# A change to a kernel

A Trainium2 kernel in Tile. Each change is traced through the code before it is run; then its result is given, and at the end why.

## The inputs

From the reference program:

~~~python
kernel_name = 'mk_pixart_seq_d4_seqx_r4_32abc5'
~~~

The reference program's inputs, by name, type and shape:

~~~text
x: float32 [16, 256, 256]
cond_1024: float32 [16, 256]
ctx_1024: float32 [16, 77, 256]
mask_BxS2_bf1: bool [16, 77]
mask_SxS_bk0: bool [256, 256]
L0_xcond_adaLN_W: float32 [256, 2304]
L0_xcond_adaLN_b: float32 [2304]
L0_xcond_norm1_w: float32 [256]
L0_xcond_qkv_W: float32 [256, 768]
L0_xcond_attn_out_W: float32 [256, 256]
L0_xcond_normc_w: float32 [256]
L0_xcond_cq_W: float32 [256, 256]
L0_xcond_ck_W: float32 [256, 256]
L0_xcond_cv_W: float32 [256, 256]
L0_xcond_co_W: float32 [256, 256]
L0_xcond_norm2_w: float32 [256]
L0_xcond_mlp_W1: float32 [256, 1024]
L0_xcond_mlp_b1: float32 [1024]
L0_xcond_mlp_W2: float32 [1024, 256]
L0_xcond_mlp_b2: float32 [256]
L1_xcond_Wq: float32 [256, 256]
L1_xcond_bq: float32 [256]
L1_xcond_Wkv: float32 [256, 512]
L1_xcond_bkv: float32 [512]
L1_xcond_Wp: float32 [256, 256]
L1_xcond_bp: float32 [256]
L1_xcond_Wss_q: float32 [256, 512]
L1_xcond_bss_q: float32 [512]
L1_xcond_Wss_kv: float32 [256, 512]
L1_xcond_bss_kv: float32 [512]
L2_xcond_W_mod: float32 [256, 1536]
L2_xcond_b_mod: float32 [1536]
L2_xcond_W_qkv: float32 [256, 768]
L2_xcond_b_qkv: float32 [768]
L2_xcond_W_proj: float32 [256, 256]
L2_xcond_b_proj: float32 [256]
L2_xcond_W_qc: float32 [256, 256]
L2_xcond_b_qc: float32 [256]
L2_xcond_W_kvc: float32 [256, 512]
L2_xcond_b_kvc: float32 [512]
L2_xcond_W_cproj: float32 [256, 256]
L2_xcond_b_cproj: float32 [256]
L2_xcond_W_mlp1: float32 [256, 1024]
L2_xcond_b_mlp1: float32 [1024]
L2_xcond_W_mlp2: float32 [1024, 256]
L2_xcond_b_mlp2: float32 [256]
L3_xcond_ln1_w: float32 [512, 256]
L3_xcond_ln1_b: float32 [512]
L3_xcond_ln2_w: float32 [512, 256]
L3_xcond_ln2_b: float32 [512]
L3_xcond_ln3_w: float32 [512, 256]
L3_xcond_ln3_b: float32 [512]
L3_xcond_qkv_w: float32 [768, 256]
L3_xcond_sa_out_w: float32 [256, 256]
L3_xcond_q_w: float32 [256, 256]
L3_xcond_k_w: float32 [256, 256]
L3_xcond_v_w: float32 [256, 256]
L3_xcond_ca_out_w: float32 [256, 256]
L3_xcond_ffn_w1: float32 [1024, 256]
L3_xcond_ffn_b1: float32 [1024]
L3_xcond_ffn_w2: float32 [256, 1024]
L3_xcond_ffn_b2: float32 [256]
~~~

## The kernel

This version passes the check below.

~~~python
from contextlib import ExitStack
import numpy as np
import concourse.bass as bass
import concourse.tile as tile
from concourse import mybir
from concourse.masks import make_identity
from concourse._compat import with_exitstack
F32 = mybir.dt.float32
U8 = mybir.dt.uint8
AF = mybir.ActivationFunctionType
ALU = mybir.AluOpType
AX = mybir.AxisListType
B, N, D, H, HD, LC, FF = 16, 256, 256, 16, 16, 77, 1024
P = 128
NT = N // P
NC = D // P
NF = FF // P
CT = B * LC
FLT_MAX = float(np.finfo(np.float32).max)
SCALE = 0.25
TW = 128 * 4
BLOCKS = {
    "a": [("q", 256), ("qr", 256), ("k", 256), ("kr", 256), ("v", 256), ("o", 256),
          ("cq", 256), ("ck", 256), ("cv", 256), ("co", 256)],
    "b": [("w1", 1024), ("w2", 1024)],
    "c": [("xq", 256), ("xk", 256), ("xv", 256), ("xo", 256),
          ("q", 256), ("k", 256), ("v", 256), ("o", 256),
          ("cq", 256), ("ck", 256), ("cv", 256), ("co", 256)],
    "d": [("w1", 1024), ("w2", 1024)],
    "e": [("q", 256), ("qr", 256), ("k", 256), ("kr", 256), ("v", 256), ("o", 256),
          ("cq", 256), ("cqr", 256), ("ck", 256), ("ckr", 256), ("cv", 256), ("co", 256)],
    "f": [("w1", 1024), ("w2", 1024)],
}
WMAX = 2 * 256 * 12
VECS = [("head", 8),
        ("m0a", 4), ("m0x", 4), ("m0m", 4), ("m1q", 4), ("m1k", 4),
        ("m2a", 4), ("m2m", 4), ("m3a", 4), ("m3x", 4), ("m3m", 4),
        ("n0a", 2), ("n0x", 2), ("n0m", 2),
        ("b1_0", 8), ("b1_2", 8), ("b1_3", 8),
        ("bq1", 2), ("bk1", 2), ("bq2", 2), ("bk2", 2), ("bqc2", 2), ("bkc2", 2)]
VOFF, _o = {}, 0
for _n, _c in VECS:
    VOFF[_n] = _o
    _o += _c
NV = _o
ROWS = ["g0a", "g0x", "g0m", "g2a", "g2m", "mlp0", "p1", "p2", "cp2", "mlp2", "mlp3", "v1", "v2", "vc2"]
ROW = {n: i for i, n in enumerate(ROWS)}
GATES = {"g0a": 0, "g0x": 1, "g0m": 2, "g2a": 3, "g2m": 4}
@with_exitstack
def pixart_kernel(ctx: ExitStack, tc: tile.TileContext, x, cond_t, ctx_in, mask_c, mask_s, tables, vecs, rows,
                  mod0, mod1, mod2, mod3, wa, wb, wc, wd, we, wf, out):
    nc = tc.nc
    PSUM = bass.MemoryType.PSUM
    BF16 = mybir.dt.bfloat16
    BIG = float(2.0 ** 120)
    const = ctx.enter_context(tc.tile_pool(name="const", bufs=1))
    wpool = ctx.enter_context(tc.tile_pool(name="weights", bufs=1))
    cpool = ctx.enter_context(tc.tile_pool(name="ctxT", bufs=2))
    work = ctx.enter_context(tc.tile_pool(name="work", bufs=2))
    small = ctx.enter_context(tc.tile_pool(name="small", bufs=4))
    ps_s = ctx.enter_context(tc.tile_pool(name="ps_s", bufs=2, space=PSUM))
    ps_e = ctx.enter_context(tc.tile_pool(name="ps_e", bufs=2, space=PSUM))
    ps_v = ctx.enter_context(tc.tile_pool(name="ps_v", bufs=1, space=PSUM))
    ps_m = ctx.enter_context(tc.tile_pool(name="ps_m", bufs=2, space=PSUM))
    ident = const.tile([P, P], F32, name="ident")
    make_identity(nc, ident)
    identb = const.tile([P, P], BF16, name="identb")
    nc.vector.tensor_copy(identb, ident)
    nhalf = const.tile([P, NT], F32, name="nhalf")
    nc.gpsimd.memset(nhalf, -0.5)
    onesb = const.tile([P, P], BF16, name="onesb")
    nc.gpsimd.memset(onesb, 1.0)
    condT = const.tile([P, NC, B], F32, name="condT")
    nc.sync.dma_start(condT, cond_t)
    vec = const.tile([P, NV], F32, name="vec")
    nc.sync.dma_start(vec, vecs)
    row = const.tile([B, D], F32, name="row")
    nc.sync.dma_start(row, rows)
    x_sb = const.tile([P, B, NT, D], F32, name="x_sb")
    mb = const.tile([P, NT, N], BF16, name="mb")
    mbT = const.tile([P, NT, N], BF16, name="mbT")
    kbm = const.tile([P, B, LC], BF16, name="kbm")
    kbT = const.tile([P, B], F32, name="kbT")
    tab = const.tile([P, 4, N], F32, name="tab")
    cos_k, sin_k, cos_q, sin_q = (tab[:, i, :] for i in range(4))
    scondT = const.tile([P, NC, B], F32, name="scondT")
    grow = const.tile([B, len(GATES), D], F32, name="grow")
    def vcol(name, i=0):
        return vec[:, VOFF[name] + i:VOFF[name] + i + 1]
    def pick(j, n):
        return ident[0:B, j:j + 1].to_broadcast([B, n])
    ident_x = ident.rearrange("p (r x) -> p x r", x=32)
    par = const.tile([P, 2], F32, name="par")
    spot = const.tile([P, 2], F32, name="spot")
    for p in range(2):
        nc.vector.tensor_reduce(par[:, p:p + 1], ident_x[:, HD * p:HD * p + HD, :], AX.XY, ALU.add)
        nc.vector.tensor_reduce(spot[:, p:p + 1], ident_x[:, HD * (1 - p), :], AX.X, ALU.add)
    open_ = const.tile([P, 2], F32, name="open_")
    nc.vector.tensor_scalar(open_, spot, -1.0, 1.0, ALU.mult, ALU.add)
    openq = const.tile([P, 2], F32, name="openq")
    nc.vector.tensor_scalar_mul(openq, open_, SCALE)
    hot = const.tile([P, 4, 32], F32, name="hot")
    nc.gpsimd.memset(hot, 0.0)
    for j in range(4):
        nc.gpsimd.memset(hot[:, j, j:j + 1], 1.0)
    mxs = []
    for j in range(3):
        m = const.tile([P, NT, 2, P], F32, name=f"mxt{j}")
        nc.gpsimd.memset(m, 0.0)
        mxs.append(m)
    qbias, kbias = {}, {}
    for n in ("bq1", "bq2", "bqc2"):
        t = const.tile([P, 2, NC], F32, name=f"qb_{n}")
        for p in range(2):
            nc.vector.tensor_scalar(t[:, p, :], vec[:, VOFF[n]:VOFF[n] + NC], openq[:, p:p + 1], None, ALU.mult)
        qbias[n] = t
    for n in ("bk1", "bk2", "bkc2"):
        t = const.tile([P, 2, NC], F32, name=f"kb_{n}")
        for p in range(2):
            nc.vector.tensor_scalar(t[:, p, :], vec[:, VOFF[n]:VOFF[n] + NC], par[:, p:p + 1], spot[:, p:p + 1],
                                    ALU.mult, ALU.add)
        kbias[n] = t
    def load_weights(src, block):
        tag = "wm" if len(BLOCKS[block]) == 2 else "wa"
        w = wpool.tile([P, 2 * 2048 if tag == "wm" else WMAX], F32, tag=tag, name=f"w_{block}")
        nc.sync.dma_start(w[:, 0:src.shape[1]], src)
        views, off = {}, 0
        for name, cols in BLOCKS[block]:
            if name == "w2":
                views[name] = w[:, off:off + NF * D].rearrange("p (c n) -> p c n", n=D)
                off += NF * D
            else:
                views[name] = w[:, off:off + NC * cols].rearrange("p (c n) -> p c n", n=cols)
                off += NC * cols
        return views
    mods = {}
    def modulation(name, src, col, width, shift_at, scale_at, c_t, bias, norm=None, gate=None):
        w = work.tile([P, NC, 768], F32, tag="wmod", bufs=1, name=f"wmod_{name}")
        nc.sync.dma_start(w[:, :, 0:width], src[:, :, col:col + width])
        ps = ps_m.tile([P, TW], F32, tag="m", name=f"psmod_{name}")
        ps4 = ps[:, 0:4 * B].rearrange("p (s b) -> p s b", b=B)
        for s, at in enumerate((shift_at, scale_at)):
            for c in range(NC):
                for k in range(NC):
                    nc.tensor.matmul(ps4[:, 2 * s + c, :], lhsT=w[:, k, at + c * P:at + (c + 1) * P], rhs=c_t[:, k, :],
                                     start=(k == 0), stop=(k == NC - 1))
        m = const.tile([P, 4, B], F32, name=f"mod_{name}")
        v = vec[:, VOFF[bias]:VOFF[bias] + 4].unsqueeze(2).to_broadcast([P, 4, B])
        nc.vector.tensor_tensor(m, ps4, v, ALU.add)
        if norm is None:
            nc.vector.tensor_scalar_add(m[:, 2:4, :], m[:, 2:4, :], 1.0)
        else:
            for c in range(NC):
                nc.vector.tensor_scalar(m[:, 2 + c, :], m[:, 2 + c, :], 1.0, vcol(norm, c), ALU.add, ALU.mult)
        mods[name] = m
        if gate is not None:
            pg = ps_m.tile([P, TW], F32, tag="m", name=f"psgate_{name}")
            nc.tensor.matmul(pg[0:B, 0:D], lhsT=pick(ROW[gate], B), rhs=row, start=True, stop=False)
            for k in range(NC):
                nc.tensor.matmul(pg[0:B, 0:D], lhsT=c_t[:, k, :], rhs=w[:, k, 512:768], start=False, stop=(k == NC - 1))
            nc.vector.tensor_copy(grow[:, GATES[gate], :], pg[0:B, 0:D])
    def norm_stats(src, parts, n, eps_list, name):
        st = small.tile([P, n, 6], F32, tag="st", name=f"st_{name}")
        mv = small.tile([P, n, 2], F32, tag="mv", name=f"mv_{name}")
        for t in range(n):
            nc.vector.bn_stats(st[0:parts, t, :], src[0:parts, t, :])
            nc.vector.bn_aggr(mv[0:parts, t, :], st[0:parts, t, :])
        rstds = []
        for i, eps in enumerate(eps_list):
            r = small.tile([P, n], F32, tag=f"rstd{i}", name=f"rstd{i}_{name}")
            nc.gpsimd.tensor_scalar_add(r[0:parts], mv[0:parts, :, 1], eps)
            nc.gpsimd.tensor_tensor(r[0:parts], r[0:parts], nhalf[0:parts, 0:n], ALU.pow)
            rstds.append(r)
        return mv, rstds
    def norm_steps(s, b, eps, mod, name):
        def stats():
            s["mv"], (s["rstd"],) = norm_stats(x_sb[:, b], P, NT, [eps], name)
        def scale():
            xn = work.tile([P, NT, D], F32, tag="xn", name=f"xn_{name}")
            for t in range(NT):
                nc.vector.tensor_scalar(xn[:, t, :], x_sb[:, b, t, :], s["mv"][:, t, 0:1], s["rstd"][:, t:t + 1],
                                        ALU.subtract, ALU.mult)
            s["xn"] = xn
        def turn():
            pt = ps_m.tile([P, NC, N], F32, tag="m", name=f"pt_{name}")
            for c in range(NC):
                for t in range(NT):
                    nc.tensor.transpose(pt[:, c, t * P:(t + 1) * P], s["xn"][:, t, c * P:(c + 1) * P], ident)
            xT = work.tile([P, NC, N], F32, tag="xT", name=f"xT_{name}")
            if mod is None:
                nc.scalar.copy(xT, pt)
            else:
                for c in range(NC):
                    nc.scalar.activation(xT[:, c, :], pt[:, c, :], AF.Identity,
                                         scale=mod[:, 2 + c, b:b + 1], bias=mod[:, c, b:b + 1])
            s["xT"] = xT
        return [stats, scale, turn]
    def context_T(names, epss):
        tiles = [cpool.tile([P, NC, CT], F32, tag="ctxT", name=f"ctxT_{n}") for n in names]
        for j in range(0, CT, P):
            rows_n = min(P, CT - j)
            c_in = work.tile([P, 1, D], F32, tag="cin", name=f"cin_{names[0]}_{j}")
            nc.sync.dma_start(c_in[0:rows_n, 0, :], ctx_in[j:j + rows_n, :])
            normed = [e for e in epss if e is not None]
            if normed:
                mv, rstds = norm_stats(c_in, rows_n, 1, normed, f"c{names[0]}_{j}")
            for i, eps in enumerate(epss):
                if eps is None:
                    src = c_in
                else:
                    src = work.tile([P, 1, D], F32, tag="cn", name=f"cn_{names[i]}_{j}")
                    nc.vector.tensor_scalar(src[0:rows_n, 0, :], c_in[0:rows_n, 0, :], mv[0:rows_n, 0, 0:1],
                                            rstds[normed.index(eps)][0:rows_n, 0:1], ALU.subtract, ALU.mult)
                pt = ps_m.tile([P, TW], F32, tag="m", name=f"ptc_{names[i]}_{j}")
                pt3 = pt[:, 0:NC * P].rearrange("p (c q) -> p c q", c=NC)
                for c in range(NC):
                    nc.tensor.transpose(pt3[:, c, 0:rows_n], src[0:rows_n, 0, c * P:(c + 1) * P],
                                        ident[0:rows_n, 0:rows_n])
                nc.scalar.copy(tiles[i][:, :, j:j + rows_n], pt3[:, :, 0:rows_n])
        return tiles
    def project_T(dst, w, xT, n):
        for g in range(NC):
            for k in range(NC):
                nc.tensor.matmul(dst[:, g, :], lhsT=w[:, k, g * P:(g + 1) * P], rhs=xT[:, k, :],
                                 start=(k == 0), stop=(k == NC - 1))
    def turned_part(w, xT, n, half, table, tag, name):
        ps = ps_m.tile([P, TW], F32, tag="m", name=f"ps{tag}_{name}")
        p3 = ps[:, 0:NC * n].rearrange("p (c n) -> p c n", n=n)
        project_T(p3, w, xT, n)
        reps = NC * (n // half)
        t = work.tile([P, reps, half], F32, tag=f"rope{tag}", bufs=1, name=f"r{tag}_{name}")
        nc.vector.tensor_tensor(t, ps[:, 0:NC * n].rearrange("p (u n) -> p u n", n=half),
                                table[:, 0:half].unsqueeze(1).to_broadcast([P, reps, half]), ALU.mult)
        return t.rearrange("p u n -> p (u n)")
    def query_steps(s, w, wr, bias, half, name):
        def new():
            s["qS"] = work.tile([P, NC, 2, N], F32, tag="qS", name=f"qS_{name}")
            return s["qS"]
        def plain():
            qS = new()
            ps = ps_m.tile([P, NC, N], F32, tag="m", name=f"psq_{name}")
            project_T(ps, w, s["xT"], N)
            if bias is None:
                for p in range(2):
                    nc.scalar.activation(qS[:, :, p, :], ps, AF.Copy, scale=openq[:, p:p + 1])
            else:
                for g in range(NC):
                    for p in range(2):
                        nc.scalar.activation(qS[:, g, p, :], ps[:, g, :], AF.Identity, scale=openq[:, p:p + 1],
                                             bias=qbias[bias][:, p, g:g + 1])
        def part1():
            s["r1"] = turned_part(w, s["xT"], N, half, cos_q, "1", f"q{name}")
        def part2():
            r2 = turned_part(wr, s["xT"], N, half, sin_q, "2", f"q{name}")
            q1 = work.tile([P, NC, N], F32, tag="q1", name=f"q1_{name}")
            nc.gpsimd.tensor_add(q1.rearrange("p c n -> p (c n)"), s["r1"], r2)
            qS = new()
            for p in range(2):
                nc.vector.tensor_scalar(qS[:, :, p, :], q1, open_[:, p:p + 1], None, ALU.mult)
        return [plain] if wr is None else [part1, part2]
    def key_steps(s, w, wr, src, n, bias, half, name):
        def plain():
            ps = ps_m.tile([P, TW], F32, tag="m", name=f"psk_{name}")
            p3 = ps[:, 0:NC * n].rearrange("p (c n) -> p c n", n=n)
            project_T(p3, w, src(), n)
            kz = s["kz"] = work.tile([P, NC, 2, n], F32, tag="kz", name=f"kz_{name}")
            if bias is None:
                for p in range(2):
                    nc.scalar.activation(kz[:, :, p, :], p3, AF.Identity, scale=par[:, p:p + 1],
                                         bias=spot[:, p:p + 1])
            else:
                for g in range(NC):
                    for p in range(2):
                        nc.scalar.activation(kz[:, g, p, :], p3[:, g, :], AF.Identity, scale=par[:, p:p + 1],
                                             bias=kbias[bias][:, p, g:g + 1])
        def part1():
            s["r1"] = turned_part(w, src(), n, half, cos_k, "1", f"k{name}")
        def part2():
            r2 = turned_part(wr, src(), n, half, sin_k, "2", f"k{name}")
            k1 = work.tile([P, NC, n], F32, tag="q1", name=f"k1_{name}")
            nc.gpsimd.tensor_add(k1.rearrange("p c n -> p (c n)"), s["r1"], r2)
            kz = s["kz"] = work.tile([P, NC, 2, n], F32, tag="kz", name=f"kz_{name}")
            for p in range(2):
                nc.vector.tensor_scalar(kz[:, :, p, :], k1, par[:, p:p + 1], spot[:, p:p + 1], ALU.mult, ALU.add)
        return [plain] if wr is None else [part1, part2]
    def value_steps(s, w, src, n, bias, name):
        def plain():
            nk = (n + P - 1) // P
            rows_n = min(n, P)
            v = work.tile([P, nk, H // 2, 3, HD], F32, tag="v", name=f"v_{name}")
            vf = v[0:rows_n].rearrange("p t h z w -> p (t h) z w")
            nc.gpsimd.memset(vf[:, :, 1, :], 0.0)
            ps = ps_m.tile([P, TW], F32, tag="m", name=f"psv_{name}")
            xT = src()
            for t in range(nk):
                o = ps[0:rows_n, t * D:(t + 1) * D]
                if bias is not None:
                    nc.tensor.matmul(o, lhsT=pick(ROW[bias], rows_n), rhs=row, start=True, stop=False)
                for k in range(NC):
                    nc.tensor.matmul(o, lhsT=xT[:, k, t * P:t * P + rows_n], rhs=w[:, k, :],
                                     start=(k == 0 and bias is None), stop=(k == NC - 1))
            nc.scalar.copy(vf[:, :, 0:3:2, :],
                           ps[0:rows_n, 0:nk * D].rearrange("p (h z w) -> p h z w", z=2, w=HD))
            s["v"] = v.rearrange("p t h z w -> p t h (z w)")
        return [plain]
    def residual_steps(s, b, lhsT, w, nk, bias, gate, name, parts=1):
        def part(i):
            if i == 0:
                s["po"] = ps_m.tile([P, NT, D], F32, tag="m", name=f"po_{name}")
            seq = [(t, k) for t in range(NT) for k in range(nk)]
            n = len(seq) // parts
            for t, k in seq[i * n:(i + 1) * n]:
                if k == 0 and bias is not None:
                    nc.tensor.matmul(s["po"][:, t, :], lhsT=pick(ROW[bias], P), rhs=row, start=True, stop=False)
                nc.tensor.matmul(s["po"][:, t, :], lhsT=lhsT(k, t), rhs=w[:, k, :],
                                 start=(k == 0 and bias is None), stop=(k == nk - 1))
        def gate_row():
            pg = ps_m.tile([P, TW], F32, tag="m", name=f"pg_{name}")
            nc.tensor.matmul(pg[:, 0:D], lhsT=pick(b, P), rhs=grow[:, GATES[gate], :], start=True, stop=True)
            s["gb"] = work.tile([P, 1, D], F32, tag="gb", name=f"gb_{name}")
            nc.scalar.copy(s["gb"][:, 0, :], pg[:, 0:D])
        def add():
            if gate is None:
                nc.vector.tensor_tensor(x_sb[:, b], x_sb[:, b], s["po"], ALU.add)
                return
            tmp = work.tile([P, NT, D], F32, tag="tmp", bufs=1, name=f"tmp_{name}")
            nc.vector.tensor_tensor(tmp, s["po"], s["gb"].to_broadcast([P, NT, D]), ALU.mult)
            nc.gpsimd.tensor_add(x_sb[:, b].rearrange("p t d -> p (t d)"), x_sb[:, b].rearrange("p t d -> p (t d)"),
                                 tmp.rearrange("p t d -> p (t d)"))
        steps = [(lambda i=i: part(i)) for i in range(parts)] + [add]
        return steps if gate is None else [gate_row] + steps
    def max_step(s, g, t, r, masked, name):
        def run():
            ps = ps_s.tile([P, 2, N], F32, tag="s", name=f"s_{name}")
            R = slice(32 * r, 32 * r + 32)
            if masked:
                nc.tensor.matmul(ps, lhsT=identb, rhs=mb[:, t, :].unsqueeze(1).to_broadcast([P, 2, N]),
                                 start=True, stop=False)
            for p in range(2):
                nc.tensor.matmul(ps[:, p, :], lhsT=s["qS"][R, g, p, t * P:(t + 1) * P], rhs=s["kz"][R, g, p, :],
                                 start=not masked, stop=not masked or p == 1)
            m = s["mx", g].rearrange("q t p c -> q t (p c)")
            at = HD + 32 * r
            nc.vector.tensor_reduce(m[:, t, at:at + P - HD + 1:P - HD], ps, AX.X, ALU.max, negate=True)
        return run
    def max_step_cross(s, g, r, b, masked, name):
        def run():
            full = ps_s.tile([P, TW], F32, tag="s", name=f"s_{name}")
            ps = full[:, 0:4 * LC].rearrange("p (u k) -> p u k", k=LC)
            R = slice(32 * r, 32 * r + 32)
            if masked:
                nc.tensor.matmul(ps, lhsT=onesb[32 * r:32 * r + 1, :],
                                 rhs=kbm[32 * r:32 * r + 1, b, :].unsqueeze(1).to_broadcast([1, 4, LC]),
                                 start=True, stop=False)
            for t in range(NT):
                for p in range(2):
                    nc.tensor.matmul(ps[:, 2 * t + p, :], lhsT=s["qS"][R, g, p, t * P:(t + 1) * P],
                                     rhs=s["kz"][R, g, p, :], start=not masked,
                                     stop=not masked or (t == NT - 1 and p == 1))
            m = s["mx", g].rearrange("q t p c -> q t (p c)")
            at = HD + 32 * r
            nc.vector.tensor_reduce(m[:, :, at:at + P - HD + 1:P - HD],
                                    ps.rearrange("q (t p) k -> q t p k", p=2), AX.X, ALU.max, negate=True)
        return run
    turn_no = [0]
    def max_begin(s, g):
        def run():
            s["mx", g] = mxs[turn_no[0] % len(mxs)]
            turn_no[0] += 1
        return run
    def max_turn(s, g, name):
        def run():
            pt = ps_m.tile([P, 2, N], F32, tag="m", name=f"mt_{name}")
            for p in range(2):
                for t in range(NT):
                    nc.tensor.transpose(pt[:, p, t * P:(t + 1) * P], s["mx", g][:, t, p, :], ident)
            qx = s["qx", g] = work.tile([P, 2, N], F32, tag="qx", bufs=3, name=f"qx_{name}")
            nc.vector.tensor_tensor(qx, s["qS"][:, g], pt, ALU.add)
        return run
    def exp_step(s, g, kc, r, n, masked, b, name):
        def run():
            ps = ps_e.tile([P, 2, N], F32, tag="e", name=f"se_{name}")
            R = slice(32 * r, 32 * r + 32)
            rows_n = min(n, P)
            whole = masked and n == N
            if whole:
                nc.tensor.matmul(ps, lhsT=identb, rhs=mbT[:, kc, :].unsqueeze(1).to_broadcast([P, 2, N]),
                                 start=True, stop=False)
            for p in range(2):
                nc.tensor.matmul(ps[0:rows_n, p, :], lhsT=s["kz"][R, g, p, kc * P:kc * P + rows_n],
                                 rhs=s["qx", g][R, p, :], start=not whole, stop=not whole or p == 1)
            e = s["e", g, kc, r] = work.tile([P, 2, N], F32, tag="e", bufs=9, name=f"e_{name}")
            if masked and n != N:
                nc.scalar.activation(e[0:rows_n], ps[0:rows_n], AF.Exp, bias=kbT[0:rows_n, b:b + 1])
            else:
                nc.scalar.activation(e[0:rows_n], ps[0:rows_n], AF.Exp)
        return run
    def weigh_step(s, g, kc, n, name):
        def run():
            nk = (n + P - 1) // P
            rows_n = min(n, P)
            if g == 0 and kc == 0:
                s["av"] = ps_v.tile([P, NC, N], F32, tag="av", name=f"av_{name}")
                s["sm"] = ps_v.tile([P, N], F32, tag="sm", name=f"sm_{name}")
            for p in range(2):
                for r in range(4):
                    nc.tensor.matmul(s["av"][32 * r:32 * r + 32, g, :],
                                     lhsT=s["v"][0:rows_n, kc, 4 * g + r, HD * p:HD * p + 32],
                                     rhs=s["e", g, kc, r][0:rows_n, p, :],
                                     start=(p == 0 and kc == 0), stop=(p == 1 and kc == nk - 1))
                for r in range(4):
                    nc.tensor.matmul(s["sm"][32 * r:32 * r + 32, :], lhsT=hot[0:rows_n, 2 * g + p, :],
                                     rhs=s["e", g, kc, r][0:rows_n, p, :],
                                     start=(g == 0 and p == 0 and kc == 0),
                                     stop=(g == NC - 1 and p == 1 and kc == nk - 1))
        return run
    def divide_steps(s, name):
        def take():
            s["avs"] = work.tile([P, NC, N], F32, tag="avs", bufs=1, name=f"avs_{name}")
            nc.scalar.copy(s["avs"], s["av"])
            s["sms"] = work.tile([P, N], F32, tag="sms", bufs=1, name=f"sms_{name}")
            nc.scalar.copy(s["sms"], s["sm"])
        def turn():
            pt = ps_m.tile([P, NT, P], F32, tag="m", name=f"st_{name}")
            for t in range(NT):
                nc.tensor.transpose(pt[:, t, :], s["sms"][:, t * P:(t + 1) * P], ident)
            rec = s["rec"] = small.tile([P, NT, NC, 8], F32, tag="rec", bufs=2, name=f"rec_{name}")
            for t in range(NT):
                nc.vector.reciprocal(rec[:, t].rearrange("q g (r p) -> q r g p", p=2),
                                     pt[:, t, :].rearrange("q (r x) -> q r x", x=32)[:, :, 0:4]
                                     .rearrange("q r (g p) -> q r g p", p=2))
            s["rx"] = work.tile([P, NT, NC, P], F32, tag="rx", bufs=1, name=f"rx_{name}")
            nc.vector.tensor_copy(s["rx"].rearrange("q t g (h w) -> q (t g h) w", w=HD),
                                  rec.rearrange("q t g h -> q (t g h)").unsqueeze(2)
                                  .to_broadcast([P, NT * NC * 8, HD]))
        def spread():
            pr = ps_m.tile([P, NC, N], F32, tag="m", name=f"pr_{name}")
            for g in range(NC):
                for t in range(NT):
                    nc.tensor.transpose(pr[:, g, t * P:(t + 1) * P],
                                        s["rx"][:, t, g, :], ident)
            s["oT"] = work.tile([P, NC, N], F32, tag="oT", name=f"oT_{name}")
            nc.vector.tensor_tensor(s["oT"], s["avs"], pr, ALU.mult)
        return [take, turn, spread]
    events = []
    lane = [0.0]
    def at(time, step):
        events.append((time, len(events), step))
    def emit():
        for _, _, step in sorted(events, key=lambda e: e[:2]):
            step()
        events.clear()
        lane[0] = 0.0
    class Block:
        def __init__(self, b, name, n, pre, w_o, bias_o, gate, masked=False):
            self.b, self.name, self.n, self.pre_of = b, name, n, pre
            self.w_o, self.bias_o, self.gate, self.masked = w_o, bias_o, gate, masked
            self.units = 8 if n == N else 4
            self.s = {}
        def place(self, t0, before):
            s, n, g_len = self.s, self.n, self.units
            nk = (n + P - 1) // P
            pre = self.pre_of(s, f"{self.name}{self.b}")
            for i, f in enumerate(pre):
                at(t0 - before + (i + 0.5) * before / (len(pre) + 1), f)
            for g in range(NC):
                tg = t0 + g * g_len
                at(tg - 0.5, max_begin(s, g))
                for j in range(g_len):
                    nm = f"{self.name}{self.b}_{g}{j}"
                    if n == N:
                        at(tg + j, max_step(s, g, j // 4, j % 4, self.masked, nm))
                    else:
                        at(tg + j, max_step_cross(s, g, j, self.b, self.masked, nm))
                te = tg + g_len
                at(te + 1.2, max_turn(s, g, f"{self.name}{self.b}_{g}"))
                te = lane[0] = max(te + 2.3, lane[0])
                for j in range(g_len):
                    at(te + j, exp_step(s, g, j // 4, j % 4, n, self.masked, self.b, f"{self.name}{self.b}_{g}{j}"))
                for kc in range(nk):
                    at(te + 4 * kc + 4.5, weigh_step(s, g, kc, n, f"{self.name}{self.b}"))
                lane[0] += g_len
            end = lane[0] + 1.2
            nm = f"{self.name}{self.b}"
            post = divide_steps(s, nm) + residual_steps(
                s, self.b, lambda k, t: s["oT"][:, k, t * P:(t + 1) * P], self.w_o, NC, self.bias_o, self.gate, nm)
            for i, f in enumerate(post):
                at(end + 1.4 * i, f)
            return end + 1.4 * len(post)
    def run_attention(kinds):
        done = {}
        nxt = [0] * len(kinds)
        t, last = 12.0, 12.0
        while any(i < B for i in nxt):
            best = None
            for j in range(len(kinds)):
                b = nxt[j]
                if b == B or (j and b >= nxt[j - 1]):
                    continue
                ready = done.get((j - 1, b), -1e9) + last
                if best is None or max(ready, t) < best[0] - 1e-6 or (max(ready, t) <= best[0] + 1e-6 and j > best[1]):
                    best = (max(ready, t), j)
            t0, j = best
            b = nxt[j]
            nxt[j] += 1
            blk = kinds[j](b)
            done[j, b] = blk.place(t0, last)
            last = 2.0 * blk.units
            t = t0 + last
        emit()
    def self_kind(w, eps, mod, half, biases, masked, gate, bias_o, name):
        bq, bk, bv = biases
        def make(b):
            def pre(s, nm):
                return (norm_steps(s, b, eps, mod, nm) + query_steps(s, w["q"], w.get("qr"), bq, half, nm)
                        + key_steps(s, w["k"], w.get("kr"), lambda: s["xT"], N, bk, half, nm)
                        + value_steps(s, w["v"], lambda: s["xT"], N, bv, nm))
            return Block(b, name, N, pre, w["o"], bias_o, gate, masked)
        return make
    def cross_kind(w, p_, eps, mod, rotary, ctxT, biases, masked, gate, bias_o, name):
        bq, bk, bv = biases
        def make(b):
            cT = ctxT[:, :, b * LC:(b + 1) * LC]
            def pre(s, nm):
                return (norm_steps(s, b, eps, mod, nm)
                        + key_steps(s, w[p_ + "k"], w[p_ + "kr"] if rotary else None, lambda: cT, LC, bk, LC, nm)
                        + value_steps(s, w[p_ + "v"], lambda: cT, LC, bv, nm)
                        + query_steps(s, w[p_ + "q"], w[p_ + "qr"] if rotary else None, bq, N, nm))
            return Block(b, name, LC, pre, w[p_ + "o"], bias_o, gate, masked)
        return make
    def run_mlp(w, eps, mod, func, b1, b2, gate, name, after=None):
        pools = ((ps_s, "s"), (ps_e, "e"))
        for b in range(B):
            s, nm, t0 = {}, f"{name}{b}", 12.0 * b
            for i, f in enumerate(norm_steps(s, b, eps, mod, nm)):
                at(t0 - 11 + 3 * i, f)
            hs = {}
            def hidden(i, s=s, hs=hs, nm=nm):
                pool, tag = pools[i % 2]
                ph = pool.tile([P, 2, N], F32, tag=tag, name=f"ph_{nm}_{i}")
                h = hs[i] = work.tile([P, 2, N], F32, tag="e", bufs=9, name=f"h_{nm}_{i}")
                for j in range(2):
                    f = 2 * i + j
                    for k in range(NC):
                        nc.tensor.matmul(ph[:, j, :], lhsT=w["w1"][:, k, f * P:(f + 1) * P], rhs=s["xT"][:, k, :],
                                         start=(k == 0), stop=(k == NC - 1))
                    nc.scalar.activation(h[:, j, :], ph[:, j, :], func, bias=vcol(b1, f))
            for i in range(4):
                at(t0 + 2 * i, lambda i=i, hidden=hidden: hidden(i))
            post = residual_steps(s, b, lambda k, t, hs=hs: hs[k // 2][:, k % 2, t * P:(t + 1) * P], w["w2"], NF,
                                  b2, gate, nm, parts=2)
            for i, f in enumerate(post):
                at(t0 + 8.5 + 2 * i, f)
            if after is not None:
                at(t0 + 8.5 + 2 * len(post), lambda b=b: after(b))
        emit()
    modulation("0a", mod0, 0, 768, 0, 256, condT, "m0a", norm="n0a", gate="g0a")
    for b in range(2):
        nc.sync.dma_start(x_sb[:, b], x[b].rearrange("(t p) d -> p t d", p=P))
    w = load_weights(wa, "a")
    nc.sync.dma_start(tab, tables)
    m8 = work.tile([P, NT, N], U8, tag="m8", bufs=1, name="m8")
    nc.sync.dma_start(m8, mask_s.rearrange("(t p) k -> p t k", p=P))
    mf = work.tile([P, NT, N], F32, tag="xn", name="mf")
    nc.vector.tensor_scalar(mf, m8, -1.0, BIG, ALU.add, ALU.mult)
    nc.vector.tensor_copy(mb, mf)
    pmt = ps_m.tile([P, NT, N], F32, tag="m", name="pmt")
    for c in range(NT):
        for t in range(NT):
            nc.tensor.transpose(pmt[:, c, t * P:(t + 1) * P], mf[:, t, c * P:(c + 1) * P], ident)
    nc.vector.tensor_copy(mbT, pmt)
    c8 = work.tile([P, B, LC], U8, tag="c8", bufs=1, name="c8")
    nc.sync.dma_start(c8.rearrange("p b k -> p (b k)"), mask_c.partition_broadcast(P))
    nc.vector.tensor_scalar(kbm, c8, -1.0, BIG, ALU.add, ALU.mult)
    pkb = ps_m.tile([P, TW], F32, tag="m", name="pkb")
    for b in range(B):
        nc.tensor.matmul(pkb[0:LC, b:b + 1], lhsT=kbm[0:1, b, :], rhs=onesb[0:1, 0:1], start=True, stop=True)
    nc.vector.tensor_copy(kbT[0:LC], pkb[0:LC, 0:B])
    for b in range(2, B):
        nc.sync.dma_start(x_sb[:, b], x[b].rearrange("(t p) d -> p t d", p=P))
    modulation("0x", mod0, 768, 768, 0, 256, condT, "m0x", norm="n0x", gate="g0x")
    (ctxT,) = context_T(["0"], [None])
    nob = (None, None, None)
    run_attention([
        self_kind(w, 1e-5, mods["0a"], P, nob, True, "g0a", None, "a"),
        cross_kind(w, "c", 1e-5, mods["0x"], False, ctxT, nob, True, "g0x", None, "ac"),
    ])
    modulation("0m", mod0, 1536, 768, 0, 256, condT, "m0m", norm="n0m", gate="g0m")
    w = load_weights(wb, "b")
    run_mlp(w, 1e-5, mods["0m"], AF.Gelu_apprx_tanh, "b1_0", "mlp0", "g0m", "b")
    nc.scalar.activation(scondT, condT, AF.Silu)
    modulation("1q", mod1, 0, 512, 256, 0, scondT, "m1q")
    modulation("1k", mod1, 512, 512, 256, 0, scondT, "m1k")
    modulation("2a", mod2, 0, 768, 0, 256, scondT, "m2a", gate="g2a")
    modulation("2m", mod2, 768, 768, 0, 256, scondT, "m2m", gate="g2m")
    w = load_weights(wc, "c")
    ctx1, ctx2 = context_T(["1", "2"], [1e-5, 1e-6])
    for c in range(NC):
        c3 = ctx1[:, c, :].rearrange("p (b k) -> p b k", k=LC)
        nc.vector.tensor_tensor(c3, c3, mods["1k"][:, 2 + c, :].unsqueeze(2).to_broadcast([P, B, LC]), ALU.mult)
        nc.vector.tensor_tensor(c3, c3, mods["1k"][:, c, :].unsqueeze(2).to_broadcast([P, B, LC]), ALU.add)
    run_attention([
        cross_kind(w, "x", 1e-5, mods["1q"], False, ctx1, ("bq1", "bk1", "v1"), False, None, "p1", "cx"),
        self_kind(w, 1e-6, mods["2a"], None, ("bq2", "bk2", "v2"), False, "g2a", "p2", "c"),
        cross_kind(w, "c", 1e-6, None, False, ctx2, ("bqc2", "bkc2", "vc2"), False, None, "cp2", "cc"),
    ])
    w = load_weights(wd, "d")
    run_mlp(w, 1e-6, mods["2m"], AF.Gelu_apprx_tanh, "b1_2", "mlp2", "g2m", "d")
    modulation("3a", mod3, 0, 512, 256, 0, condT, "m3a")
    modulation("3x", mod3, 512, 512, 256, 0, condT, "m3x")
    modulation("3m", mod3, 1024, 512, 256, 0, condT, "m3m")
    w = load_weights(we, "e")
    (ctxT,) = context_T(["3"], [None])
    run_attention([
        self_kind(w, 1e-5, mods["3a"], N, nob, False, None, None, "e"),
        cross_kind(w, "c", 1e-5, mods["3x"], True, ctxT, nob, False, None, None, "ec"),
    ])
    w = load_weights(wf, "f")
    run_mlp(w, 1e-5, mods["3m"], AF.Gelu, "b1_3", "mlp3", None, "f",
            after=lambda b: nc.sync.dma_start(out[b].rearrange("(t p) d -> p t d", p=P), x_sb[:, b]))
def _lay_out(i):
    f = {k: np.asarray(v) for k, v in i.items()}
    def kn(w):
        k, n = w.shape
        return np.ascontiguousarray(w.reshape(k // P, P, n).transpose(1, 0, 2))
    def flat(*ws):
        return np.concatenate([kn(w).reshape(P, -1) for w in ws], axis=1)
    turned = np.arange(D) ^ 8
    def cols(v):
        return v.reshape(-1, P).T
    L0, L1, L2, L3 = ({k[len(p):]: v for k, v in f.items() if k.startswith(p)}
                      for p in ("L0_xcond_", "L1_xcond_", "L2_xcond_", "L3_xcond_"))
    def thirds(w):
        return [w[:, j * D:(j + 1) * D] for j in range(w.shape[1] // D)]
    q0, k0, v0 = thirds(L0["qkv_W"])
    k1, v1 = thirds(L1["Wkv"])
    q2, k2, v2 = thirds(L2["W_qkv"])
    kc2, vc2 = thirds(L2["W_kvc"])
    q3, k3, v3 = thirds(L3["qkv_w"].T)
    cq3, ck3 = L3["q_w"].T, L3["k_w"].T
    b0, b2 = L0["adaLN_b"].reshape(9, D), L2["b_mod"].reshape(6, D)
    s1q, s1k = L1["bss_q"].reshape(2, D), L1["bss_kv"].reshape(2, D)
    s3 = [L3[f"ln{j}_b"].reshape(2, D) for j in (1, 2, 3)]
    bqkv2, bkv1, bkvc2 = L2["b_qkv"].reshape(3, D), L1["bkv"].reshape(2, D), L2["b_kvc"].reshape(2, D)
    v = {
        "head": np.eye(8, dtype=np.float32).repeat(HD, axis=1),
        "m0a": b0[0:2], "m0x": b0[3:5], "m0m": b0[6:8], "m1q": s1q[::-1], "m1k": s1k[::-1],
        "m2a": b2[0:2], "m2m": b2[3:5], "m3a": s3[0][::-1], "m3x": s3[1][::-1], "m3m": s3[2][::-1],
        "n0a": L0["norm1_w"], "n0x": L0["normc_w"], "n0m": L0["norm2_w"],
        "b1_0": L0["mlp_b1"], "b1_2": L2["b_mlp1"], "b1_3": L3["ffn_b1"],
        "bq1": L1["bq"], "bk1": bkv1[0], "bq2": bqkv2[0], "bk2": bqkv2[1], "bqc2": L2["b_qc"], "bkc2": bkvc2[0],
    }
    r = {
        "g0a": b0[2], "g0x": b0[5], "g0m": b0[8], "g2a": b2[2], "g2m": b2[5],
        "mlp0": L0["mlp_b2"], "p1": L1["bp"], "p2": L2["b_proj"], "cp2": L2["b_cproj"], "mlp2": L2["b_mlp2"],
        "mlp3": L3["ffn_b2"], "v1": bkv1[1], "v2": bqkv2[2], "vc2": bkvc2[1],
    }
    rows = np.zeros((B, D), np.float32)
    for n, j in ROW.items():
        rows[j] = r[n]
    inv_freq = (1.0 / np.float32(10000.0) ** (np.arange(0, HD, 2, dtype=np.float32) / HD)).astype(np.float32)
    ang = np.outer(inv_freq[np.arange(P) % 8], np.arange(N, dtype=np.float32)).astype(np.float32)
    sign = np.where(np.arange(P) % HD < 8, -1.0, 1.0).astype(np.float32)[:, None]
    cos, sin = np.cos(ang), np.sin(ang) * sign
    tables = np.stack([cos, sin, cos * np.float32(SCALE), sin * np.float32(SCALE)], axis=1).astype(np.float32)
    return {
        "x": f["x"],
        "cond_t": kn(f["cond_1024"].T),
        "ctx_in": f["ctx_1024"].reshape(CT, D),
        "mask_c": f["mask_BxS2_bf1"].reshape(CT),
        "mask_s": f["mask_SxS_bk0"],
        "tables": tables,
        "vecs": np.concatenate([cols(np.ascontiguousarray(v[n])) for n, _ in VECS], axis=1),
        "rows": rows,
        "mod0": kn(L0["adaLN_W"]),
        "mod1": kn(np.concatenate([L1["Wss_q"], L1["Wss_kv"]], axis=1)),
        "mod2": kn(L2["W_mod"]),
        "mod3": kn(np.concatenate([L3[f"ln{j}_w"].T for j in (1, 2, 3)], axis=1)),
        "wa": flat(q0, q0[:, turned], k0, k0[:, turned], v0, L0["attn_out_W"],
                   L0["cq_W"], L0["ck_W"], L0["cv_W"], L0["co_W"]),
        "wb": flat(L0["mlp_W1"], L0["mlp_W2"]),
        "wc": flat(L1["Wq"], k1, v1, L1["Wp"], q2, k2, v2, L2["W_proj"], L2["W_qc"], kc2, vc2, L2["W_cproj"]),
        "wd": flat(L2["W_mlp1"], L2["W_mlp2"]),
        "we": flat(q3, q3[:, turned], k3, k3[:, turned], v3, L3["sa_out_w"].T,
                   cq3, cq3[:, turned], ck3, ck3[:, turned], L3["v_w"].T, L3["ca_out_w"].T),
        "wf": flat(L3["ffn_w1"].T, L3["ffn_w2"].T),
    }
def kernel(**inputs):
    import concourse.bacc as _bacc
    import concourse.tile as _tile
    from concourse.bass_utils import run_bass_kernel_spmd as _run
    nc = _bacc.Bacc("TRN2", target_bir_lowering=False, num_devices=1)
    arrays, args = {}, []
    for name, a in _lay_out(inputs).items():
        a = np.ascontiguousarray(a)
        arrays[f"in_{name}_dram"] = a
        args.append(nc.dram_tensor(f"in_{name}_dram", a.shape, mybir.dt.from_np(a.dtype), kind="ExternalInput").ap())
    args.append(nc.dram_tensor("out_0_dram", (B, N, D), F32, kind="ExternalOutput").ap())
    with _tile.TileContext(nc) as tc:
        pixart_kernel(tc, *args)
    r = _run(nc, [arrays], core_ids=[0])
    return r.results[0]["out_0_dram"]
~~~

## The check

Each version is built for the chip and then run in the instruction-level simulator with its race detector on. The run must end, and the outputs must be finite and agree with the reference within bounds. A version can fail by a data race, a semaphore race, a deadlock, NaN or inf, wrong values, a read of memory that it has not written, or a refusal by the build. The simulator fills memory that was never written with NaN and refuses most reads of bytes that still belong to an earlier tile. Tile gives a tile its slot at its first write; tiles of one tag take their slots in the order in which the code first writes them, while other ready work may be reordered; a deadlock over slots is found when the kernel is built. The race detector takes semaphore waits and drains, with what follows from them, as order. Queue order serves between TensorE's matmuls and transposes, except in the row-tile case below; on another engine it does not order a compute instruction's write after an earlier compute instruction's read, whatever the distance. It also counts as data races, when nothing orders them, two engines on one PSUM bank and 32-partition quadrant, reads included; two matmuls from different row tiles of one tiling mode into one bank and quadrant; and two Pool instructions in which different Q7 cores both read or both write the same 16 partitions, the cores being counted from each operand's start partition. A wait on an engine's compute instruction covers its earlier compute instructions. Most reads of SBUF or PSUM bytes last written under another tensor's name are refused, padding included.

## Change 1, to the kernel above

~~~diff
--- before.py
+++ after.py
@@ -50,6 +50,7 @@
 def pixart_kernel(ctx: ExitStack, tc: tile.TileContext, x, cond_t, ctx_in, mask_c, mask_s, tables, vecs, rows,
                   mod0, mod1, mod2, mod3, wa, wb, wc, wd, we, wf, out):
     nc = tc.nc
+    ctx.enter_context(tc.manual_schedule())
     PSUM = bass.MemoryType.PSUM
     BF16 = mybir.dt.bfloat16
     BIG = float(2.0 ** 120)
~~~

### Trace

1. The diff has one hunk. It enters `tc.manual_schedule()` on `ctx` right after `nc = tc.nc`, before any pool, so it covers every instruction of the kernel. No shape, operand, tag, `bufs` or bank changes. The name says that the written order becomes the issue order. Its body is not printed, and the trace takes that reading.

2. Operands and engines: nothing new to check. Dependencies are still derived by the framework. The space is the same.

3. What the change removes is the freedom to move ready work ahead of an instruction that waits for a slot. Question: does the written order ever first-write a third tile of a two-slot tag before the last read of the first tile? The order comes from `sorted(events, key=lambda e: e[:2])`, so times must be computed.

4. First attention run, `run_attention` with t=12, last=12. Self b0 is placed at 12, then last=16, t=28. In `place`, group 0 exps start at max(12+8+2.3, 0)=22.3 and group 1 exps at 30.3, the last at 37.3. The lane is 38.3, end is 39.5, and six post steps give done=47.9. Self b1 goes to 28 (done 63.9) and self b2 to 44 (done 79.9). At t=60 cross b0 is ready at 47.9+16=63.9, so self b3 takes 60. At t=76 cross b0 ties with self b4 and wins by `j > best[1]`; last becomes 8, t=84. Cross b1 is ready at 63.9+8=71.9, ties at 84 and wins.

5. Early trip, self b2: its eight pre steps sit at 28+(i+0.5)*16/9. `kz` (i=6) comes at 39.6, after b0's last exp at 37.3. `v` (i=7) comes at 41.3, after b0's last weigh at 30.3+8.5=38.8. `qS` (i=4) comes at 36, after b0's `max_turn` at 29.2. These three tags close in written order here.

6. Middle trip, self b3 at 60: the lane stands at 70.3, so its group 0 exps run 70.3 to 77.3 and group 1 exps 78.3 to 85.3. The last weigh is at 86.8. Cross b0 at 76 has before=16 and six pre steps: `kz` at 60+3.5*16/7=68, `v` at 70.3. Cross b1 at 84 has before=8: `kz` at 76+3.5*8/7=80, `v` at 81.1.

7. Tag `kz` comes from `work`, `bufs=2`. At time 80 the live tiles are self b3's (exps still written at 80.3 to 85.3) and cross b0's (its scores have not been written yet). Cross b1's `kz` therefore needs self b3's slot.

8. Could engine queues still run past this? The write is `nc.scalar.activation(kz[:, :, p, :], p3, AF.Identity, ...)`, on ScalarE. It must wait for self b3's last read, the matmul `lhsT=s["kz"][R, g, p, ...]` at 85.3. The exps at 80.3 to 85.3 are six, each with a new `ps_e` tile of two slots. Each such tile is freed only by `nc.scalar.activation(e[0:rows_n], ps[0:rows_n], AF.Exp)`, written after the `kz` write on the same ScalarE queue. The Trainium skill's PSUM page says that the ScalarE queue is strict FIFO. At most two of the six fit, so the third matmul waits for an Exp behind the blocked Identity. The cycle is closed whatever the engine speeds.

9. Is the slot perhaps obtained otherwise? A tag shares exactly `bufs` slots, and self b2's tile had already been replaced by cross b0's. The same crossing recurs with `v`: cross b1's `nc.scalar.copy(vf...)` at 81.1 needs the slot that self b3's weigh at 86.8 still reads, and that weigh needs later Exp results. With free reordering the later Exps pass the blocked write, which breaks the cycle; fixed order does not.

10. Remaining places: `mxs` are persistent tiles with tracked dependencies, so order costs only time. `po` on tag `m` spans two steps, but the other slot can serve transient tiles in between if slots come from the free pool. `run_mlp` need not be traced further, since the first attention run stops earlier. Data races and wrong values are not introduced, as semaphores are still generated.

11. Forecast: pinning the written order makes cross b1's `kz` wait for self b3's score matmuls while these wait for Exps issued behind it. This is certain under fixed order and would be met while the kernel is built, as a slot deadlock. The remaining doubt is only whether the unseen context manager really fixes the order.

Verdict before the run: it deadlocks (chance of passing: 6 in 100).

### Result

The version deadlocked.

~~~text
DeadlockException: Deadlock detected!
Tile wmod_1q_10692 (needed by I-10693, InstDMACopy from kernel.py::140) is waiting for a slot of tag 'wmod' of pool 'work' (bufs=1); all of that tag's slots are held by wmod_0m_9421.
Tile v_ac1_1732 (needed by I-1733, InstMemset from kernel.py::293) is waiting for a slot of tag 'v' of pool 'work' (bufs=2); all of that tag's slots are held by v_a3_1213, v_ac0_1469.
Tile kz_ac1_1716 (needed by I-1717, InstActivation from kernel.py::270) is waiting for a slot of tag 'kz' of pool 'work' (bufs=2); all of that tag's slots are held by kz_a3_1180, kz_ac0_1437.
Tile mt_ac0_0_1738 (needed by I-1739, InstMatmult from kernel.py::377) is waiting for a slot of tag 'm' of pool 'ps_m' (bufs=2); all of that tag's slots are held by psk_ac1_1711, psv_ac1_1734.
If the tiles on a line above must be live at the same time, raise bufs= for their tag or give some of them another tag.
  line 700, in kernel: with _tile.TileContext(nc) as tc:
~~~

## Trying a fix

Steps 7 to 9 found it: kz_ac1_1716 and v_ac1_1732 need slots that kz_a3_1180 and v_a3_1213 hold; the blocked writes leave psk_ac1_1711 and psv_ac1_1734 unread. A repair must write a block's tiles after the last reads two blocks back.

~~~diff
--- before.py
+++ after.py
@@ -507,5 +507,5 @@
             blk = kinds[j](b)
             done[j, b] = blk.place(t0, last)
-            last = 2.0 * blk.units
+            last = 2.0 * blk.units + 8.0
             t = t0 + last
         emit()
~~~

A self block placed at T is followed at T+24 or later; its last exp is at T+25.3 and last weigh at T+26.8. With before at least 16, the block after next writes kz, qS and v no earlier than T+32. Cross blocks finish at T+14.8, before T+16. No space is added. The m, e, qx and MLP tags also close in written order; the context manager's unseen rules and a hidden fault remain the doubt. Chance of passing: 86 in 100.

The patched version passed the check.

The run confirms that the respaced order builds and passes; it does not test a smaller gap, and the patched version was not run on a chip. The "must" above is too strict: `kz_ac0` was written at 68, before self b2's last read at 69.3, and the message does not report that crossing, since the two remaining score matmuls could still issue; the message also offers a larger `bufs`. The time T+14.8 is a cross block's last weigh; its divide and residual steps run on from T+15.5. The patch cures the fault and keeps `manual_schedule`. It gives up overlap in the written order: after a self block at T, the next block's scores start at T+24 instead of T+16, while that block's exps end at T+25.3. The one line serves all three attention runs.

## Why change 1 failed

The rule that decides the case is that a tag shares `bufs` slots, so under a fixed order a tile's first write must not stand ahead of reads that free its slot but are queued behind it. It comes from the code and the message.

What the trace misplaced is where TensorE stops. With ScalarE blocked, `psk_ac1` keeps one `m` slot, and `psv_ac1` keeps the other, since its copy cannot pass. The transposes of `max_turn` for cross b0, written at 81.2, find none. Self b3's score matmuls at 81.3 and later stand behind them on the same queue, and they are the reads that would free its `kz`. The `wmod_1q` line likely follows downstream.

In the passing kernel the scheduler could run those later reads past the blocked instructions; that freedom, not the slot count alone, protected `kz` and `v`.

On a chip. The build stops while the instructions are being ordered, so no program exists and nothing reaches a chip.

The trace in hindsight. Steps 6 and 7 decided it: the `kz` write at 80 against reads until 85.3.

Step 7, "its scores have not been written yet": cross b0's first group of `max_step_cross` is written at 76 to 79; its second group, at 80 to 83, and its exp scores come later. Step 8, "the third matmul waits for an Exp behind the blocked Identity": that matmul, at 82.3, stands behind the transposes at 81.2, which stop TensorE first for want of an `m` slot. The `ps_e` limit would bind only later. Step 11 repeats this when it says that the score matmuls wait for Exps. Step 9, "`nc.scalar.copy(vf...)` at 81.1 needs the slot": the first write is `nc.gpsimd.memset(vf[:, :, 1, :], 0.0)`, InstMemset in the message.

Step 1's fixed-order reading was a guess, which the result supports. The patched version fits it too: moving only the written times was enough to pass.

To carry over. When a change pins issue order, compute the written times of overlapping blocks, and for each tag see at each tile's first write whether `bufs` earlier tiles still have their last read to come; then walk each queue, including the shared PSUM tag, to see what stands behind the blocked write.
